# A change to a kernel

A Trainium2 kernel in raw Bass. Each change is traced through the code before it is run; then its result is given, and at the end why.

## The inputs

From the reference program:

~~~python
kernel_name = 'mk_cond_resid_d2_seqx_r4_274de9'
~~~

The reference program's inputs, by name, type and shape:

~~~text
x: float32 [4, 512, 512]
cond_2048: float32 [4, 512]
L0_cond_rms_weight: float32 [512]
L0_cond_Wk: float32 [512, 512]
L0_cond_Wo: float32 [512, 512]
L0_cond_ln_gamma: float32 [512]
L0_cond_ln_beta: float32 [512]
L1_cond_ada_w: float32 [512, 3072]
L1_cond_ada_b: float32 [3072]
L1_cond_qkv_w: float32 [512, 6144]
L1_cond_qkv_b: float32 [6144]
L1_cond_out_w: float32 [2048, 512]
L1_cond_out_b: float32 [512]
L1_cond_ffn_w1: float32 [512, 2048]
L1_cond_ffn_b1: float32 [2048]
L1_cond_ffn_w2: float32 [2048, 512]
L1_cond_ffn_b2: float32 [512]
~~~

## The kernel

This version passes the check below. Parts that the changes do not touch are left out, as marked.

~~~python
from contextlib import ExitStack
import concourse.bass as bass
from concourse import mybir
F32 = mybir.dt.float32
F32R = mybir.dt.float32r
ACT = mybir.ActivationFunctionType
ALU = mybir.AluOpType
AX_X = mybir.AxisListType.X
P = 128
B = 4
S = 512
D = 512
KT = D // P
TT = S // P
H = 16
DH = 128
HG = 4
G = H // HG
MLP = 2048
JG = MLP // 512
NBLK = 8
PB = S // NBLK // TT
SCALE = float(DH) ** -0.5
EPS = 1e-6
HI, LO = 0, 1
MQ, MK, MV, MO = 0, 1, 2, 3
PAIRS = ((HI, HI), (HI, LO), (LO, HI))
SLOTS = B * HG
def group_order(first, last):
    steps = [("X", 0, k) for k in range(KT)] if first else []
    steps += [("K", 0, 0, KT), ("Q", 0, 0, KT)] + [("V", 0, j) for j in range(TT)]
    steps += [("S", 0, t) for t in range(TT)]
    for n in range(SLOTS):
        b, more = n // HG, n < SLOTS - 1
        if more:
            steps += [("K", n + 1, 0, 4), ("C", n, 0), ("Q", n + 1, 0, 2), ("C", n, 1),
                      ("Q", n + 1, 2, 4), ("C", n, 2), ("C", n, 3)]
        else:
            steps += [("C", n, j) for j in range(TT)]
        if n % HG == 0 and n:
            steps += [("V", b, j) for j in range(TT)] + [("Y", b - 1, i) for i in range(TT)]
        if first and n % HG == 2 and b < B - 1:
            steps += [("X", b + 1, k) for k in range(KT)]
        if last and n >= SLOTS - 2:
            steps += [("X", n - SLOTS + 2, k) for k in range(KT)]
        if more:
            steps += [("D", n, 0), ("S", n + 1, 0), ("S", n + 1, 1), ("D", n, 1), ("D", n, 2),
                      ("S", n + 1, 2), ("S", n + 1, 3), ("D", n, 3)]
        else:
            steps += [("D", n, j) for j in range(TT)]
    return steps + [("Y", B - 1, i) for i in range(TT)]
def mlp_order():
    steps = [("H", 0, j) for j in range(4)]
    for u in range(B * JG):
        if u + 1 in (2, 3):
            steps += [("X", u + 1, k) for k in range(KT)]
        if u + 1 < B * JG:
            steps += [("H", u + 1, j) for j in range(4)]
        steps += [("Z", u, i) for i in range(TT)]
    return steps
def after(tiles, extra):
    out = []
    for t in tiles:
        out.append(t)
        out += extra.get(t, [])
    assert len(out) == len(tiles) + sum(map(len, extra.values()))
    return out
class Plan:
    def __init__(self, order):
        self.order = order
        self.done = []
        for s in order:
            if s[0] in "KQ":
                if s[3] == KT:
                    self.done.append((s[0], s[1]))
            elif s[0] == "D":
                if s[2] == TT - 1:
                    self.done.append(("O", s[1]))
            else:
                self.done.append(s)
        m_tiles = [t for t in self.done if t[0] in "XKQVOYZ"]
        self.at = {t: n for n, t in enumerate(m_tiles)}
        self.tiles = len(m_tiles)
        self.hi_at = {t: n for n, t in enumerate(t for t in m_tiles if t[0] not in "YZ")}
        self.his = len(self.hi_at)
        assert self.tiles % 4 == 0
FIRST, MIDDLE, LAST, MLP_PLAN = (Plan(group_order(True, False)), Plan(group_order(False, False)),
                                 Plan(group_order(False, True)), Plan(mlp_order()))
NS = SLOTS * TT
def plan_of(g):
    return MIDDLE if not isinstance(g, int) else FIRST if g == 0 else LAST if g == G - 1 else MIDDLE
def m_base(g):
    return 0 if isinstance(g, int) and g == 0 else MIDDLE.tiles * g + (FIRST.tiles - MIDDLE.tiles)
def hi_base(g):
    return 0 if isinstance(g, int) and g == 0 else MIDDLE.his * g + (FIRST.his - MIDDLE.his)
M_MLP = m_base(G - 1) + LAST.tiles
HI_MLP = hi_base(G - 1) + LAST.his
FIRST_EXTRA = {}
for _b in range(1, B):
    _p = _b - 1
    for _i in range(TT):
        FIRST_EXTRA[("V", _p, _i)] = [("sum", _b, _i)]
    if _p == 0:
        FIRST_EXTRA[("K", 1)] = [("aff", _b, 0)]
        FIRST_EXTRA[("Q", 1)] = [("aff", _b, 1)]
        FIRST_EXTRA[("O", 0)] = [("aff", _b, 2)]
        FIRST_EXTRA[("K", 2)] = [("aff", _b, 3)]
        FIRST_EXTRA[("O", 1)] = [("hat", _b, 0), ("hat", _b, 1)]
        FIRST_EXTRA[("K", 3)] = [("hat", _b, 2), ("hat", _b, 3)]
    else:
        for _i in range(TT):
            FIRST_EXTRA[("Y", _p - 1, _i)] = [("aff", _b, _i)]
        FIRST_EXTRA[("K", HG * _p + 2)] = [("hat", _b, 0), ("hat", _b, 1)]
        FIRST_EXTRA[("K", HG * _p + 3)] = [("hat", _b, 2), ("hat", _b, 3)]
LAST_EXTRA = {}
for _b in range(2):
    _n = HG * (_b + 1)
    LAST_EXTRA[("O", _n)] = [("res", _b, 0)]
    LAST_EXTRA[("K", _n + 2)] = [("res", _b, 1)]
    LAST_EXTRA[("O", _n + 1)] = [("res", _b, 2)]
    LAST_EXTRA[("K", _n + 3)] = [("res", _b, 3)]
    LAST_EXTRA[("O", _n + 2)] = [("hat", _b, 0), ("hat", _b, 1)]
    LAST_EXTRA[("K", _n + 4)] = [("hat", _b, 2), ("hat", _b, 3)]
MLP_EXTRA = {}
for _b in (2, 3):
    for _i in range(TT):
        MLP_EXTRA[("H", _b - 1, _i)] = [("res", _b, _i)]
        MLP_EXTRA[("Z", _b - 2, _i)] = [("hat", _b, _i)]
def build(nc, x, cond, rms_w, Wk, Wo, gamma, beta, ada_w, ada_b, qkv_w, qkv_b, out_w, out_b,
          ffn_w1, ffn_b1, ffn_w2, ffn_b2, out):
    ctx = ExitStack()
    with ctx:
        def sb(name, shape, dt=F32, stack=ctx):
            return stack.enter_context(nc.sbuf_tensor(name, shape, dt))
        def sem(name):
            return ctx.enter_context(nc.semaphore(name))
        x_mid = nc.dram_tensor("x_mid", (B, S, D), F32, kind="Internal").ap()
        xx_mid = nc.dram_tensor("xx_mid", (B, S, D), F32, kind="Internal").ap()
        xT_mid = [nc.dram_tensor(f"xT_mid{n}", (B, P, 2 * KT * S), F32, kind="Internal").ap() for n in range(2)]
        proj_mid = nc.dram_tensor("proj_mid", (B, D), F32, kind="Internal").ap()
        ada_mid = nc.dram_tensor("ada_mid", (B, 6 * D), F32, kind="Internal").ap()
        acc = sb("acc", [P, B * TT, D])
        W = sb("W", [P, 4, 2, 4, 512], F32R)
        raw = sb("raw", [P, 4, 512])
        prob = sb("prob", [P, TT, S])
        wide = sb("wide", [P, 2, D])
        proj = sb("proj", [P, D])
        ident = sb("ident", [P, P])
        cols = sb("cols", [P, 64])
        group_cols = sb("group_cols", [P, 12])
        ada_cols = sb("ada_cols", [P, 4, KT, B])
        neg_max = sb("neg_max", [P, TT])
        row_sum = sb("row_sum", [P, TT])
        row_inv = sb("row_inv", [P, TT])
        stats = sb("stats", [P, TT, 6])
        mean_var = sb("mean_var", [P, TT, 2])
        rstd = sb("rstd", [P, TT])
        minus_half = sb("minus_half", [P, TT])
        start = ExitStack()
        ada_raw = sb("ada_raw", [P, 4, KT, 512], stack=start)
        start.close()
        xT = sb("xT", [P, 2, 2, KT, S], F32R)
        start = ExitStack()
        WkT = sb("WkT", [P, KT, D], stack=start)
# ... lines 165 to 181 left out
        V = sb("V", [P, 2, TT, 512], F32R)
        probT = sb("probT", [P, 2, TT, S], F32R)
        later = ExitStack()
        O = sb("O", [P, 2, HG, S], F32R, stack=later)
        later.close()
        xx_in = sb("xx_in", [P, 2, TT, D])
        QK = sb("QK", [P, 2, 2, S], F32R)
        hid = [V, probT]
        cond_sb = proj[0:B, :]
        ps_s = ctx.enter_context(nc.psum_tensor("ps_s", [P, 2, 512], F32))
        ps_c = ctx.enter_context(nc.psum_tensor("ps_c", [P, 2, 512], F32))
        ps_m = ctx.enter_context(nc.psum_tensor("ps_m", [P, 4, 512], F32))
        adaT_bank = [ps_m[:, 3, :], ps_c[:, 0, :]]
        four = [ps_s[:, 0, :], ps_s[:, 1, :], ps_c[:, 0, :], ps_c[:, 1, :]]
        def f(ap):
            return ap.bitcast(F32)
        x_loaded = [sem(f"x_loaded{b}") for b in range(B)]
        small_loaded = sem("small_loaded")
# ... lines 200 to 236 left out
        ada_psum = sem("ada_psum")
        ada_sb = sem("ada_sb")
        adaT_psum = sem("adaT_psum")
        ada_cols_sb = sem("ada_cols_sb")
# ... lines 241 to 253 left out
        raw_loaded = sem("raw_loaded")
        raw_free = sem("raw_free")
        w_scaled = sem("w_scaled")
        w_hi = sem("w_hi")
        w_split = sem("w_split")
        m_done = sem("m_done")
        m_free = sem("m_free")
        hi_done = sem("hi_done")
        s_done = sem("s_done")
# ... lines 263 to 284 left out
        def rows(ap, b):
            return ap[b].rearrange("(p i) d -> p i d", i=TT)
        ada_v = ada_w.rearrange("(k p) (c n) -> c p k n", p=P, n=512)
        qkv_v = qkv_w.rearrange("(k p) (m g c) -> m g p k c", p=P, m=3, g=G)
        ow_v = out_w.rearrange("(g h p) n -> g p h n", g=G, p=P)
        w1_v = ffn_w1.rearrange("(k p) (g c) -> g p k c", p=P, g=JG)
        w2_v = ffn_w2.rearrange("(g h p) n -> g p h n", g=JG, p=P)
        def bcast(row, parts):
            return row.rearrange("(a n) -> a n", a=1).partition_broadcast(parts)
        def pick(view, g):
            if isinstance(g, int):
                return view[g]
            return view[bass.ds(g, 1)].rearrange("a p k c -> (a p) k c")
        def xT_tile(n):
            return f(xT[:, n].rearrange("p s k t -> p (s k t)"))
        def tiles(b):
            return slice(TT * b, TT * b + TT)
        FFN_AT = [(MV, MQ), (MK, MO), (MV, MQ), (MK, MO)]
        R_MLP = 4 * G
        first_raw = [raw, raw2, raw, raw2]
        ada_buf = [ada_raw[:, n] for n in range(4)] + [Wo_sb, WkT]
        def hat_tile(stage, b, i):
            if stage:
                return acc[:, TT * b + i, :]
            return (prob if b == 0 else raw)[:, i, :]
        block = ctx.enter_context(nc.Block())
        @block.sync
        def _(sp):
            def store_xT(n, b, m):
                sp.wait_ge(m_free, m)
                sp.dma_start(xT_mid[n][b], xT_tile(b % 2)).then_inc(xT_stored[b % 2], 16)
            def load_xT(src, b):
                sp.dma_start(xT_tile(b % 2), src[b]).then_inc(xT_loaded[b % 2], 16)
            def load_raw(src, g, r):
                sp.wait_ge(raw_free, r)
                sp.sem_inc(sp_waited, 1)
                sp.dma_start(raw[:, :, :], pick(src, g)).then_inc(raw_loaded, 16)
            def init_acc(b, row):
                for i in range(TT):
                    sp.dma_start(acc[:, TT * b + i, :], bcast(row, P)).then_inc(acc_init[b], 16)
# ... lines 325 to 344 left out
            for c in range(2, 6):
                if c == 4:
                    sp.wait_ge(raw_free, 1)
                    sp.wait_ge(raw_loaded, 32)
                    sp.dma_start(raw[:, :, :], pick(qkv_v[MQ], 0)).then_inc(raw_loaded, 16)
                sp.dma_start(ada_buf[c][:, :, :], ada_v[c]).then_inc(adaw_loaded[c], 16)
            def load_proj(b):
                sp.dma_start(proj[:, :], bcast(proj_mid[b], P)).then_inc(proj_loaded, 16)
# ... lines 353 to 355 left out
            load_proj(1)
            sp.wait_ge(raw_free, 2)
            sp.wait_ge(raw_loaded, 48)
            sp.dma_start(raw2[:, :, :], pick(ow_v, 0)).then_inc(raw_loaded, 16)
            for b in range(B):
# ... lines 361 to 365 left out
                if b == 0:
                    sp.wait_ge(ada_sb, 6)
                    sp.dma_start(ada_mid, ada[:, :]).then_inc(ada_stored, 16)
                sp.wait_ge(x_stored, 16 * (b + 1))
# ... lines 370 to 373 left out
            def group(g):
                plan, base = plan_of(g), m_base(g)
                last = plan is LAST
                def used(b):
                    sp.wait_ge(m_done, base + plan.at[("Q", HG * b + 3)] + 1)
                    sp.sem_inc(sp_waited, 1)
                if plan is not FIRST:
# ... lines 381 to 383 left out
                if last:
                    sp.wait_ge(ada_stored, 16)
                    for b in range(2):
                        sp.dma_start(wide[:, b, :], bcast(ada_mid[b, 2 * D:3 * D], P)).then_inc(wide_loaded[b], 16)
                    sp.wait_ge(raw_free, 4 * g + 4)
                    sp.dma_start(raw[:, :, :], rows(x_mid, 0)).then_inc(x_back, 16)
                    used(1)
# ... lines 391 to 412 left out
            def store_xx(b):
                sp.wait_ge(xx_done, TT * (b + 1))
                sp.dma_start(rows(xx_mid, b), raw[:, :, :]).then_inc(xx_stored, 16)
                sp.wait_ge(xx_stored, 16 * (b + 1))
            def load_gate(b, part):
                if part == 2:
                    sp.wait_ge(res_done, TT * (b - 1))
                elif b < 2:
                    sp.wait_ge(res_done, TT * B)
                else:
                    sp.wait_ge(fin_done, TT * (b - 1))
                sp.dma_start(wide[:, b % 2, :], bcast(ada_mid[b, part * D:(part + 1) * D], P)) \
                    .then_inc(wide_loaded[b % 2], 16)
# ... lines 426 to 429 left out
            for b in range(2):
                store_xT(1, b, m_base(G - 1) + LAST.at[("X", b, KT - 1)] + 1)
                init_acc(b, ffn_b2)
                if b == 0:
                    sp.wait_ge(raw_free, R_MLP + 2)
                    sp.dma_start(raw[:, :, :], rows(x_mid, 2)).then_inc(x_back, 16)
            store_xx(2)
# ... lines 437 to 467 left out
        def piece(mat, q):
            return (lambda t: t[:, :, P * q:P * q + P]) if mat in (MQ, MK) else (lambda t: t[:, q, :])
        @block.gpsimd
        def _(pool):
            step = [0]
            def link(ins):
                step[0] += 1
                ins.then_inc(const_step, 1)
                pool.wait_ge(const_step, step[0])
            def hold(semaphore, value):
                pool.wait_ge(semaphore, value)
                pool.sem_inc(pool_waited, 1)
# ... lines 480 to 495 left out
            def split(mat, dst, q, r, scale, src_of):
                at = piece(mat, q)
                src, hi, lo = at(src_of), at(W[:, dst, HI]), at(W[:, dst, LO])
                if scale != 1.0:
                    nc.gpsimd.tensor_scalar(src, src, scale, 1.0, ALU.mult, ALU.mult).then_inc(w_scaled, 1)
                    hold(w_scaled, r - 2 + q + 1)
                nc.gpsimd.tensor_scalar(hi, src, 1.0, 1.0, ALU.mult, ALU.mult).then_inc(w_hi, 1)
                hold(w_hi, 4 * r + q + 1)
                nc.gpsimd.tensor_tensor(lo, src, f(hi), ALU.subtract).then_inc(w_split, 1)
            def split_pieces(mat, dst, r, pieces=range(4), scale=1.0, wait=None, src=raw):
                for q in pieces:
                    if q == 0:
                        hold(raw_loaded, 16 * (r + 1))
                    if wait is not None:
                        wait(q)
                    split(mat, dst, q, r, scale, src)
                    if q == 3:
                        hold(w_split, 4 * (r + 1))
                        pool.sem_inc(raw_free, 1)
            def inverse_std(call):
                pool.wait_ge(var_ready, call + 1)
                nc.gpsimd.tensor_scalar(rstd[:, :], mean_var[:, :, 1], 1.0, EPS, ALU.mult, ALU.add).then_inc(var_eps, 1)
                pool.wait_ge(var_eps, call + 1)
                nc.gpsimd.tensor_tensor(rstd[:, :], rstd[:, :], minus_half[:, :], ALU.pow).then_inc(rstd_ready, 1)
            def add_beta(b):
                for i in range(TT):
                    pool.wait_ge(sum_done, TT * b + i + 1)
                    nc.gpsimd.tensor_tensor(acc[:, TT * b + i, :], acc[:, TT * b + i, :], wide[:, 1, :],
                                            ALU.add).then_inc(xb_done, 1)
            def add_xx(b):
                pool.wait_ge(x_back, 16 * (b + 1))
                for i in range(TT):
                    pool.wait_ge(res_done, TT * b + i + 1)
                    nc.gpsimd.tensor_tensor(raw[:, i, :], raw[:, i, :], acc[:, TT * b + i, :],
                                            ALU.add).then_inc(xx_done, 1)
# ... lines 531 to 542 left out
            def normalise(g, n):
                for t in range(TT):
                    hold(inv_done, NS * g + TT * n + t + 1)
                    nc.gpsimd.tensor_scalar(prob[:, t, :], prob[:, t, :], row_inv[:, t:t + 1], 1.0,
                                            ALU.mult, ALU.mult).then_inc(norm_done, 1)
            def group(g):
                plan, base = plan_of(g), m_base(g)
                last = plan is LAST
                def used(tile):
                    return lambda q: hold(m_done, base + plan.at[tile] + 1)
                def head_used(q):
                    hold(m_done, base + plan.at[("Q", 12 + q)] + 1)
                for n in range(SLOTS):
# ... lines 556 to 575 left out
                    elif n == 2:
                        split_pieces(MO, MO, 4 * g + 3, wait=lambda q: hold(m_done, base + 1))
                    if last and n in (7, 11):
                        add_xx(n // HG - 1)
                        inverse_std(2 * B + n // HG - 1)
                if last:
                    split_pieces(MO, MQ, 4 * g + 5, wait=lambda q: head_used(3))
                else:
                    split_pieces(MK, MK, 4 * g + 5, range(3, 4), wait=head_used)
# ... lines 585 to 589 left out
            for b in (2, 3):
                add_xx(b)
                inverse_std(2 * B + b)
            for jg in range(1, JG):
                split_pieces(MQ, FFN_AT[jg][0], R_MLP + 2 * jg,
                             wait=lambda q: pool.wait_ge(h_done, 4 * B * (jg - 1)) if jg > 1 else None)
                split_pieces(MO, FFN_AT[jg][1], R_MLP + 2 * jg + 1,
                             wait=lambda q: pool.wait_ge(m_done, M_MLP + MLP_PLAN.at[("Z", B * jg - B - 1, TT - 1)] + 1
                                                         if jg > 1 else M_MLP))
        def act_take(act, plan, m0, tile):
            act.wait_ge(m_done, m0 + plan.at[tile] + 1)
        @block.scalar
        def _(act):
# ... lines 603 to 613 left out
            def hi(dst, bank, bias):
                if bias is None:
                    nc.scalar.copy(dst, bank).then_inc(hi_done, 1)
                else:
                    nc.scalar.activation(dst, bank, ACT.Identity, bias=bias).then_inc(hi_done, 1)
            mods = [0]
            def modulate(stage, b, k, bank):
                if b >= 2 or stage:
                    act.wait_ge(xT_stored[b % 2], 16 * (b // 2 + 2 * stage))
                mods[0] += 1
                nc.scalar.activation(bank, bank, ACT.Identity, bias=ada_cols[:, 2 * stage, k, b:b + 1],
                                     scale=ada_cols[:, 2 * stage + 1, k, b:b + 1]).then_inc(x_mod, 1)
                act.wait_ge(x_mod, mods[0])
                hi(xT[:, b % 2, HI, k, :], bank, None)
            def group(g):
                plan, base = plan_of(g), m_base(g)
                if plan is not FIRST:
                    act.wait_ge(group_cols_set, g + 1)
                for tile in plan.done:
                    kind, n = tile[0], tile[1]
                    if tile in plan.hi_at:
                        act.wait_ge(m_done, base + plan.at[tile] + 1)
                    bank = ps_m[:, plan.at[tile] % 4, :] if tile in plan.at else None
                    h = n % HG
                    if tile == ("K", 0) and plan is FIRST:
                        act.wait_ge(group_cols_set, 1)
                    if kind == "X":
                        if plan is FIRST and n == 0 and tile[2] == 0:
                            act.wait_ge(ada_cols_sb, 2)
                        modulate(0 if plan is FIRST else 1, n, tile[2], bank)
                    elif kind == "K":
                        hi(QK[:, 1, HI, :], bank, group_cols[:, HG + h:HG + h + 1])
                    elif kind == "Q":
                        hi(QK[:, 0, HI, :], bank, group_cols[:, h:h + 1])
                    elif kind == "V":
                        hi(V[:, HI, tile[2], :], bank, None)
                    elif kind == "O":
                        if plan is FIRST and n == 0:
                            act.wait_ge(ada_stored, 16)
                        hi(O[:, HI, h, :], bank, group_cols[:, 2 * HG + h:2 * HG + h + 1])
                    elif kind == "S":
                        t = tile[2]
                        act.wait_ge(max_done, NS * g + TT * n + t + 1)
                        nc.scalar.activation(prob[:, t, :], ps_s[:, (TT * n + t) % 2, :], ACT.Exp,
                                             bias=neg_max[:, t:t + 1],
                                             accum_out=row_sum[:, t:t + 1]).then_inc(exp_done, 1)
                    elif kind == "C":
                        j = tile[2]
                        act.wait_ge(c_done, NS * g + TT * n + j + 1)
# ... lines 663 to 666 left out
            group(G - 1)
            for tile in MLP_PLAN.done:
                kind, u = tile[0], tile[1]
                if kind == "X":
                    act.wait_ge(m_done, M_MLP + MLP_PLAN.at[tile] + 1)
                    modulate(1, u, tile[2], ps_m[:, MLP_PLAN.at[tile] % 4, :])
                elif kind == "H":
                    j = tile[2]
                    n = 4 * u + j
# ... lines 676 to 682 left out
        def _(dve):
            count = [0]
            def link(ins):
                count[0] += 1
                ins.then_inc(dve_step, 1)
                dve.wait_ge(dve_step, count[0])
# ... lines 689 to 724 left out
                            r[:, 8:12].unsqueeze(2).to_broadcast([1, B, NBLK]), ALU.mult).then_inc(attn_row, 1)
            dve.wait_ge(attn_col, 1)
            link(v.tensor_copy(small[:, 5:6], ps_m[0:32, 1, 100:101]))
            v.tensor_scalar(small[:, 8:12], batch_mask[:, :], small[:, 5:6], None, ALU.mult).then_inc(attn_mask, 1)
            dve.wait_ge(att_psum, 1)
            dve.wait_ge(wT_psum, KT)
            v.tensor_copy(att_sb, ps_m[:, 1, 128:144]).then_inc(att_copied, 1)
            def add_ada(c):
                dve.wait_ge(ada_psum, c + 1)
                v.tensor_tensor(ada[:, 512 * c:512 * c + 512], ada[:, 512 * c:512 * c + 512],
                                four[c % 4][0:B, :], ALU.add).then_inc(ada_sb, 1)
            def ada_columns(half):
                dve.wait_ge(adaT_psum, half + 1)
                link(v.tensor_copy(ada_cols[:, 2 * half:2 * half + 2],
                                   adaT_bank[half][:, 0:32].rearrange("p (y k b) -> p y k b", y=2, k=KT)))
                v.tensor_scalar(ada_cols[:, 2 * half + 1], ada_cols[:, 2 * half + 1], 1.0, None,
                                ALU.add).then_inc(ada_cols_sb, 2 - half)
            def moments(src, i):
                link(v.bn_stats(stats[:, i, :], src))
                last = v.bn_aggr(mean_var[:, i, :], stats[:, i, :])
                if i < TT - 1:
                    link(last)
                else:
                    last.then_inc(var_ready, 1)
            def norm_step(stage, tile):
                kind, b, i = tile
                z, a = hat_tile(stage, b, i), acc[:, TT * b + i, :]
                mean, inv = mean_var[:, i, 0:1], rstd[:, i:i + 1]
                if kind == "sum":
                    if b == 0:
                        dve.wait_ge(proj_bc, 1)
                        src = ps_m[:, 0, :]
                    else:
                        if i == 0:
                            dve.wait_ge(proj_loaded, 16 * b)
                            if b == 1:
                                dve.wait_ge(raw_free, 4)
                            else:
                                dve.wait_ge(m_done, FIRST.at[("X", b - 1, KT - 1)] + 1)
                        src = proj[:, :]
                    v.tensor_tensor(z, a, src, ALU.add).then_inc(sum_done, 1)
                    dve.wait_ge(sum_done, TT * b + i + 1)
                    moments(z, i)
                elif kind == "aff":
                    if i == 0:
                        dve.wait_ge(rstd_ready, 2 * b + 1)
                        dve.wait_ge(affine_loaded, 32)
                    link(v.scalar_tensor_tensor(out=z, in0=z, scalar=mean, in1=wide[:, 0, :],
                                                op0=ALU.subtract, op1=ALU.mult))
                    dve.wait_ge(xb_done, TT * b + i + 1)
                    link(v.scalar_tensor_tensor(out=a, in0=z, scalar=inv, in1=a, op0=ALU.mult, op1=ALU.add))
                    if i == TT - 1:
                        dve.sem_inc(x_new, 1)
                    moments(a, i)
                elif kind == "res":
                    if i == 0:
                        dve.wait_ge(wide_loaded[b % 2], 16 * (b // 2 + 1))
                        dve.wait_ge(x_back, 16 * (b + 1))
                    link(v.tensor_tensor(a, a, wide[:, b % 2, :], ALU.mult))
                    v.tensor_tensor(a, a, raw[:, i, :], ALU.add).then_inc(res_done, 1)
                    dve.wait_ge(res_done, TT * b + i + 1)
                    moments(a, i)
                else:
                    if i == 0:
                        dve.wait_ge(rstd_ready, 2 * B + b + 1 if stage else 2 * b + 2)
                    if stage:
                        dve.wait_ge(xx_done, TT * b + i + 1)
                    v.tensor_scalar(z, a, mean, inv, ALU.subtract, ALU.mult).then_inc(hat_done, 1)
            dve.wait_ge(adab_loaded, 16)
            for kind in ("sum", "aff", "hat"):
                for i in range(TT):
                    norm_step(0, (kind, 0, i))
                if kind == "sum":
                    add_ada(0)
                    add_ada(1)
            ada_columns(0)
            def inverse(g, s):
                dve.wait_ge(exp_done, NS * g + s + 1)
                v.reciprocal(row_inv[:, s % TT:s % TT + 1], row_sum[:, s % TT:s % TT + 1]).then_inc(inv_done, 1)
            def lo(dst, hi_part, bank, bias):
                if bias is None:
                    v.tensor_tensor(dst, bank, f(hi_part), ALU.subtract).then_inc(m_free, 1)
                else:
                    v.scalar_tensor_tensor(out=dst, in0=bank, scalar=bias, in1=f(hi_part), op0=ALU.add,
                                           op1=ALU.subtract).then_inc(m_free, 1)
            def set_group_cols(g):
                at = slice(0, HG) if isinstance(g, int) and g == 0 else bass.ds(HG * g, HG)
                v.tensor_copy(group_cols[:, :].rearrange("p (m h) -> p m h", m=3),
                              cols[:, 0:3 * H].rearrange("p (m h) -> p m h", m=3)[:, :, at]) \
                    .then_inc(group_cols_set, 1)
                dve.wait_ge(group_cols_set, g + 1)
            def group(g):
                plan, base, his = plan_of(g), m_base(g), hi_base(g)
                extra = {FIRST: FIRST_EXTRA, LAST: LAST_EXTRA}.get(plan, {})
                set_group_cols(g)
                for tile in after(plan.done, extra):
                    kind, n = tile[0], tile[1]
                    bank = ps_m[:, plan.at[tile] % 4, :] if tile in plan.at else None
                    h = n % HG
                    if tile in plan.hi_at:
                        dve.wait_ge(hi_done, his + plan.hi_at[tile] + 1)
                    if kind == "X":
                        lo(xT[:, n % 2, LO, tile[2], :], xT[:, n % 2, HI, tile[2], :], bank, None)
                        if plan is FIRST and n == 0 and tile[2] == KT - 1:
                            add_ada(2)
                            add_ada(3)
                    elif kind == "K":
                        lo(QK[:, 1, LO, :], QK[:, 1, HI, :], bank, group_cols[:, HG + h:HG + h + 1])
                        if plan is FIRST and n == 0:
                            add_ada(4)
                            add_ada(5)
                    elif kind == "Q":
                        lo(QK[:, 0, LO, :], QK[:, 0, HI, :], bank, group_cols[:, h:h + 1])
                    elif kind == "V":
                        lo(V[:, LO, tile[2], :], V[:, HI, tile[2], :], bank, None)
                        if plan is FIRST and n == 0 and tile[2] == TT - 1:
                            ada_columns(1)
                    elif kind == "O":
                        lo(O[:, LO, h, :], O[:, HI, h, :], bank, group_cols[:, 2 * HG + h:2 * HG + h + 1])
                    elif kind == "Y":
                        at = TT * n + tile[2]
                        dve.wait_ge(m_done, base + plan.at[tile] + 1)
                        if plan is FIRST and tile[2] == 0:
                            dve.wait_ge(acc_init[n], 16 * TT)
                        v.tensor_tensor(acc[:, at, :], acc[:, at, :], bank, ALU.add).then_inc(m_free, 1)
                    elif kind == "S":
                        s = TT * n + tile[2]
                        dve.wait_ge(s_done, NS * g + s + 1)
                        v.tensor_reduce(neg_max[:, s % TT:s % TT + 1], ps_s[:, s % 2, :], axis=AX_X, op=ALU.max,
                                        negate=True).then_inc(max_done, 1)
                        if tile[2] >= 1:
                            inverse(g, s - 1)
                        if tile[2] == TT - 1:
                            inverse(g, s)
                    elif kind == "C":
                        j = tile[2]
                        dve.wait_ge(c_hi, NS * g + TT * n + j + 1)
                        v.tensor_tensor(probT[:, LO, j, :], ps_c[:, (TT * n + j) % 2, :], f(probT[:, HI, j, :]),
                                        ALU.subtract).then_inc(c_lo, 1)
                    else:
                        norm_step(0 if plan is FIRST else 1, tile)
            group(0)
            with dve.Fori(1, G - 1) as g:
                group(g)
            group(G - 1)
            for tile in after(MLP_PLAN.done, MLP_EXTRA):
                kind, u = tile[0], tile[1]
                bank = ps_m[:, MLP_PLAN.at[tile] % 4, :] if tile in MLP_PLAN.at else None
                if kind == "X":
                    dve.wait_ge(hi_done, HI_MLP + MLP_PLAN.hi_at[tile] + 1)
                    lo(xT[:, u % 2, LO, tile[2], :], xT[:, u % 2, HI, tile[2], :], bank, None)
                elif kind == "H":
                    j = tile[2]
                    n = 4 * u + j
# ... lines 879 to 881 left out
                    v.tensor_tensor(hid[u % 2][:, LO, j, :], prob[:, j, :], f(hid[u % 2][:, HI, j, :]),
                                    ALU.subtract).then_inc(h_lo, 1)
                elif kind == "Z":
                    b, i = u % B, tile[2]
                    a = acc[:, TT * b + i, :]
                    dve.wait_ge(m_done, M_MLP + MLP_PLAN.at[tile] + 1)
                    if u < B and i == 0:
                        dve.wait_ge(acc_init[b], 2 * 16 * TT)
                    v.tensor_tensor(a, a, bank, ALU.add).then_inc(m_free, 1)
                    if u >= B * JG - B:
                        dve.wait_ge(m_free, M_MLP + MLP_PLAN.at[tile] + 1)
                        if i == 0:
                            dve.wait_ge(wide_loaded[b % 2], 16 * (2 + b // 2 + 1))
# ... lines 895 to 900 left out
        def _(pe):
# ... lines 902 to 913 left out
            def transpose_weights(m):
                pe.wait_ge((wk_loaded, wo_loaded)[m], 16)
                for k in range(KT):
                    if m:
                        pe.wait_ge(wT_sb, k + 1)
                    for r in range(KT):
                        last = tr(four[k][:, P * r:P * r + P], (Wk_sb, Wo_sb)[m][:, r, P * k:P * k + P], ident[:, :])
                    last.then_inc(wT_psum, 1)
# ... lines 922 to 935 left out
            pe.wait_ge(attn_row, 1)
            mm(ps_m[0:32, 1, 100:101], small_row[:, 64:96], ones[:, 0:1], start=True, stop=True).then_inc(attn_col, 1)
            pe.wait_ge(attn_mask, 1)
            for k in range(KT):
                last = mm(ps_m[:, 1, 128 + B * k:128 + B * k + B], blocks[:, P * k:P * k + P], small[:, 8:12],
                          start=True, stop=True)
            last.then_inc(att_psum, 1)
            pe.wait_ge(att_copied, 1)
# ... lines 944 to 947 left out
            pe.wait_ge(proj_sb, 1)
            mm(ps_m[:, 0, :], ones[:, :], proj_rows[0:1, :], start=True, stop=True).then_inc(proj_bc, 1)
            def ada_chunk(c):
                pe.wait_ge(adaw_loaded[c], 16)
                if c >= 4:
                    pe.wait_ge(ada_sb, c - 3)
                for k in range(KT):
                    last = mm(four[c % 4][0:B, :], condT[:, k, :], ada_buf[c][:, k, :],
                              start=(k == 0), stop=(k == KT - 1))
                last.then_inc(ada_psum, 1)
            def ada_transpose(half):
                pe.wait_ge(ada_sb, 2 if half == 0 else 6)
                for y in range(2):
                    for k in range(KT):
                        at, part = 16 * y + B * k, 3 * half + y
                        last = tr(adaT_bank[half][:, at:at + B], ada[:, 512 * part + P * k:512 * part + P * k + P],
                                  ident[0:B, 0:B])
                last.then_inc(adaT_psum, 1)
            for c in range(3):
                ada_chunk(c)
            ada_transpose(0)
            ada_chunk(3)
            def product(out_ap, stationary, moving, k0, k1, last_k):
                for k in range(k0, k1):
                    for n, (a, c) in enumerate(PAIRS):
                        last = mm(out_ap, stationary(a, k), moving(c, k), start=(k == 0 and n == 0),
                                  stop=(k == last_k - 1 and n == len(PAIRS) - 1))
                return last
            def transpose_x(stage, b, k, bank):
                if k == 0:
                    pe.wait_ge(hat_done, TT * (B * stage + b + 1))
                for i in range(TT):
                    last = tr(bank[:, P * i:P * i + P], hat_tile(stage, b, i)[:, P * k:P * k + P], ident[:, :])
                last.then_inc(m_done, 1)
            def group(g):
                plan, base = plan_of(g), m_base(g)
                for s in plan.order:
                    kind, n = s[0], s[1]
                    b, h = n // HG, n % HG
                    xb = xT[:, (b if kind in "KQ" else n) % 2]
                    tile = ("O", n) if kind == "D" else (s[0], s[1]) if kind in "KQ" else s
                    if tile in plan.at:
                        m = plan.at[tile]
                        bank = ps_m[:, m % 4, :]
                        first = s[2] == 0 if kind in "KQD" else True
                        if first and m >= 4:
                            pe.wait_ge(m_free, base + m - 3)
                    if kind == "X":
                        if plan is FIRST and n == 0 and s[2] == 0:
                            pe.wait_ge(ada_cols_sb, 2)
                        transpose_x(0 if plan is FIRST else 1, n, s[2], bank)
                        if plan is FIRST and n == 0 and s[2] == KT - 1:
                            ada_chunk(4)
                            ada_chunk(5)
                    elif kind in "KQ":
                        if s[2] == 0 and h == 0 and kind == "K":
                            if plan is FIRST:
                                pe.wait_ge(m_free, plan.at[("X", b, KT - 1)] + 1)
                            else:
                                pe.wait_ge(xT_loaded[b % 2], 16 * (2 * (g - 1) + b // 2 + 1))
                        mat = MK if kind == "K" else MQ
                        if s[2] == 0 and b == 0:
                            pe.wait_ge(w_split, 16 * g + (4 if kind == "K" else 8) + h + 1)
                        last = product(bank, lambda a, k: W[:, mat, a, k, P * h:P * h + P],
                                       lambda c, k: xb[:, c, k, :], s[2], s[3], KT)
                        if s[3] == KT:
                            last.then_inc(m_done, 1)
                    elif kind == "V":
                        j = s[2]
                        product(bank, lambda a, k: xb[:, a, k, P * j:P * j + P],
                                lambda c, k: W[:, MV, c, k, :], 0, KT, KT).then_inc(m_done, 1)
                        if plan is FIRST and n == 0 and j == TT - 1:
                            ada_transpose(1)
                    elif kind == "Y":
                        i = s[2]
                        if i == 0:
                            pe.wait_ge(w_split, 16 * g + 16)
                            pe.wait_ge(m_free, base + plan.at[("O", HG * n + 3)] + 1)
                        product(bank, lambda a, k: O[:, a, k, P * i:P * i + P],
                                lambda c, k: W[:, MO, c, k, :], 0, HG, HG).then_inc(m_done, 1)
                    elif kind == "S":
                        t = s[2]
                        if t == 0:
                            pe.wait_ge(m_free, base + plan.at[("Q", n)] + 1)
                        if TT * n + t >= 2:
                            pe.wait_ge(exp_done, NS * g + TT * n + t - 1)
                        product(ps_s[:, (TT * n + t) % 2, :], lambda a, k: QK[:, 0, a, P * t:P * t + P],
                                lambda c, k: QK[:, 1, c, :], 0, 1, 1).then_inc(s_done, 1)
                    elif kind == "C":
                        j = s[2]
                        if j == 0:
                            if plan is FIRST and n == 0:
                                pe.wait_ge(ada_cols_sb, 3)
                            pe.wait_ge(norm_done, NS * g + TT * n + TT)
                        if TT * n + j >= 2:
                            pe.wait_ge(c_lo, NS * g + TT * n + j - 1)
                        for t in range(TT):
                            last = tr(ps_c[:, (TT * n + j) % 2, P * t:P * t + P], prob[:, t, P * j:P * j + P],
                                      ident[:, :])
                        last.then_inc(c_done, 1)
                    elif kind == "D":
                        j = s[2]
                        if j == 0 and h == 0:
                            pe.wait_ge(m_free, base + plan.at[("V", b, TT - 1)] + 1)
                        pe.wait_ge(c_lo, NS * g + TT * n + j + 1)
                        last = product(bank, lambda a, k: V[:, a, k, P * h:P * h + P],
                                       lambda c, k: probT[:, c, k, :], j, j + 1, TT)
                        if j == TT - 1:
                            last.then_inc(m_done, 1)
                pe.wait_ge(m_free, base + plan.tiles)
            group(0)
            with pe.Fori(1, G - 1) as g:
                group(g)
            group(G - 1)
            for s in MLP_PLAN.order:
                kind, u = s[0], s[1]
                b, jg = u % B, u // B
                if s in MLP_PLAN.at:
                    m = MLP_PLAN.at[s]
                    bank = ps_m[:, m % 4, :]
                    if m >= 4:
                        pe.wait_ge(m_free, M_MLP + m - 3)
                if kind == "X":
                    transpose_x(1, u, s[2], bank)
                elif kind == "H":
                    j = s[2]
                    n = 4 * u + j
                    w1 = FFN_AT[jg][0]
                    if j == 0 and u < 2:
                        pe.wait_ge(m_free, m_base(G - 1) + LAST.at[("X", u, KT - 1)] + 1)
                    elif j == 0 and u < B:
                        pe.wait_ge(m_free, M_MLP + MLP_PLAN.at[("X", u, KT - 1)] + 1)
                    elif j == 0:
                        pe.wait_ge(xT_loaded[b % 2], 16 * (2 * (G - 1) + 2 * (jg - 1) + b // 2 + 1))
                    if b == 0:
                        pe.wait_ge(w_split, 4 * (R_MLP + 2 * jg) + j + 1)
                    if n >= 4:
                        pe.wait_ge(gelu_done, n - 3)
                    product(four[j], lambda a, k: W[:, w1, a, k, P * j:P * j + P],
                            lambda c, k: xT[:, b % 2, c, k, :], 0, KT, KT).then_inc(h_done, 1)
                else:
                    i = s[2]
                    w2 = FFN_AT[jg][1]
                    if i == 0:
                        pe.wait_ge(h_lo, 4 * u + 4)
                        if b == 0:
                            pe.wait_ge(w_split, 4 * (R_MLP + 2 * jg + 2))
                    product(bank, lambda a, k: hid[u % 2][:, a, k, P * i:P * i + P],
                            lambda c, k: W[:, w2, c, k, :], 0, 4, 4).then_inc(m_done, 1)
_INS = ["x", "cond_2048", "L0_cond_rms_weight", "L0_cond_Wk", "L0_cond_Wo", "L0_cond_ln_gamma", "L0_cond_ln_beta",
        "L1_cond_ada_w", "L1_cond_ada_b", "L1_cond_qkv_w", "L1_cond_qkv_b", "L1_cond_out_w", "L1_cond_out_b",
        "L1_cond_ffn_w1", "L1_cond_ffn_b1", "L1_cond_ffn_w2", "L1_cond_ffn_b2"]
def kernel(**inputs):
# ... lines 1101 to 1106 left out
    for name in _INS:
        a = _np.ascontiguousarray(inputs[name])
        arrays[f"in_{name}"] = a
        args.append(nc.dram_tensor(f"in_{name}", a.shape, _mybir.dt.from_np(a.dtype), kind="ExternalInput").ap())
    out = nc.dram_tensor("out_0", (B, S, D), F32, kind="ExternalOutput").ap()
    build(nc, *args, out)
    r = _run(nc, [arrays], core_ids=[0])
    return r.results[0]["out_0"]
~~~

## The check

Each version is built for the chip and then run in the instruction-level simulator with its race detector on. The run must end, and the outputs must be finite and agree with the reference within bounds. A version can fail by a data race, a semaphore race, a deadlock, NaN or inf, wrong values, a read of memory that it has not written, or a refusal by the build. The simulator fills memory that was never written with NaN and refuses most reads of bytes that still belong to an earlier tile.

## Change 1, to the kernel above

~~~diff
--- before.py
+++ after.py
@@ -28,17 +28,18 @@
 SLOTS = B * HG
 def group_order(first, last):
     steps = [("X", 0, k) for k in range(KT)] if first else []
-    steps += [("K", 0, 0, KT), ("Q", 0, 0, KT)] + [("V", 0, j) for j in range(TT)]
-    steps += [("S", 0, t) for t in range(TT)]
+    steps += [("K", 0, 0, KT), ("V", 0, 0), ("V", 0, 1), ("Q", 0, 0, KT), ("V", 0, 2), ("S", 0, 0), ("S", 0, 1),
+              ("V", 0, 3), ("S", 0, 2), ("S", 0, 3)]
     for n in range(SLOTS):
         b, more = n // HG, n < SLOTS - 1
         if more:
             steps += [("K", n + 1, 0, 4), ("C", n, 0), ("Q", n + 1, 0, 2), ("C", n, 1),
                       ("Q", n + 1, 2, 4), ("C", n, 2), ("C", n, 3)]
         else:
-            steps += [("C", n, j) for j in range(TT)]
+            steps += [("Y", b, 0, 0, HG - 1), ("Y", b, 1, 0, HG - 1), ("C", n, 0), ("C", n, 1),
+                      ("Y", b, 2, 0, HG - 1), ("C", n, 2), ("C", n, 3)]
         if n % HG == 0 and n:
-            steps += [("V", b, j) for j in range(TT)] + [("Y", b - 1, i) for i in range(TT)]
+            steps += [("V", b, j) for j in range(TT)] + [("Y", b - 1, i, 0, HG) for i in range(TT)]
         if first and n % HG == 2 and b < B - 1:
             steps += [("X", b + 1, k) for k in range(KT)]
         if last and n >= SLOTS - 2:
@@ -48,15 +49,18 @@
                       ("S", n + 1, 2), ("S", n + 1, 3), ("D", n, 3)]
         else:
             steps += [("D", n, j) for j in range(TT)]
-    return steps + [("Y", B - 1, i) for i in range(TT)]
+    return (steps + [("Y", B - 1, i, HG - 1, HG) for i in range(TT - 1)] + [("Y", B - 1, TT - 1, 0, HG)])
 def mlp_order():
-    steps = [("H", 0, j) for j in range(4)]
-    for u in range(B * JG):
-        if u + 1 in (2, 3):
-            steps += [("X", u + 1, k) for k in range(KT)]
-        if u + 1 < B * JG:
-            steps += [("H", u + 1, j) for j in range(4)]
-        steps += [("Z", u, i) for i in range(TT)]
+    def h(u):
+        return [("H", u, j) for j in range(4)]
+    def x(b):
+        return [("X", b, k) for k in range(KT)]
+    def z(u, i0=0, i1=TT):
+        return [("Z", u, i) for i in range(i0, i1)]
+    steps = h(0) + h(1) + z(0) + x(2) + z(1, 0, 2) + h(2) + z(1, 2, 3) + x(3) + z(1, 3, 4) + z(2, 0, 2)
+    steps += h(3) + z(2, 2, 4)
+    for u in range(3, B * JG):
+        steps += (h(u + 1) if u + 1 < B * JG else []) + z(u)
     return steps
 def after(tiles, extra):
     out = []
@@ -73,6 +77,9 @@
             if s[0] in "KQ":
                 if s[3] == KT:
                     self.done.append((s[0], s[1]))
+            elif s[0] == "Y":
+                if s[4] == HG:
+                    self.done.append(s[:3])
             elif s[0] == "D":
                 if s[2] == TT - 1:
                     self.done.append(("O", s[1]))
@@ -98,8 +105,9 @@
 FIRST_EXTRA = {}
 for _b in range(1, B):
     _p = _b - 1
-    for _i in range(TT):
-        FIRST_EXTRA[("V", _p, _i)] = [("sum", _b, _i)]
+    for _i, _t in enumerate([("V", 0, 0), ("V", 0, 1), ("Q", 0), ("V", 0, 2)] if _p == 0 else
+                            [("V", _p, _j) for _j in range(TT)]):
+        FIRST_EXTRA[_t] = [("sum", _b, _i)]
     if _p == 0:
         FIRST_EXTRA[("K", 1)] = [("aff", _b, 0)]
         FIRST_EXTRA[("Q", 1)] = [("aff", _b, 1)]
@@ -122,10 +130,11 @@
     LAST_EXTRA[("O", _n + 2)] = [("hat", _b, 0), ("hat", _b, 1)]
     LAST_EXTRA[("K", _n + 4)] = [("hat", _b, 2), ("hat", _b, 3)]
 MLP_EXTRA = {}
-for _b in (2, 3):
-    for _i in range(TT):
-        MLP_EXTRA[("H", _b - 1, _i)] = [("res", _b, _i)]
-        MLP_EXTRA[("Z", _b - 2, _i)] = [("hat", _b, _i)]
+for _i in range(TT):
+    MLP_EXTRA[("H", 1, _i)] = [("res", 2, _i)]
+    MLP_EXTRA[(("Z", 1, 0), ("Z", 1, 1), ("H", 2, 0), ("H", 2, 1))[_i]] = [("res", 3, _i)]
+MLP_EXTRA[("Z", 0, 0)] = [("hat", 2, _i) for _i in range(TT)]
+MLP_EXTRA[("H", 2, 3)] = [("hat", 3, _i) for _i in range(TT)]
 def build(nc, x, cond, rms_w, Wk, Wo, gamma, beta, ada_w, ada_b, qkv_w, qkv_b, out_w, out_b,
           ffn_w1, ffn_b1, ffn_w2, ffn_b2, out):
     ctx = ExitStack()
@@ -758,7 +767,7 @@
                         if i == 0:
                             dve.wait_ge(proj_loaded, 16 * b)
                             if b == 1:
-                                dve.wait_ge(raw_free, 4)
+                                dve.wait_ge(raw_free, 3)
                             else:
                                 dve.wait_ge(m_done, FIRST.at[("X", b - 1, KT - 1)] + 1)
                         src = proj[:, :]
@@ -985,11 +994,11 @@
                     kind, n = s[0], s[1]
                     b, h = n // HG, n % HG
                     xb = xT[:, (b if kind in "KQ" else n) % 2]
-                    tile = ("O", n) if kind == "D" else (s[0], s[1]) if kind in "KQ" else s
+                    tile = ("O", n) if kind == "D" else s[:2] if kind in "KQ" else s[:3]
                     if tile in plan.at:
                         m = plan.at[tile]
                         bank = ps_m[:, m % 4, :]
-                        first = s[2] == 0 if kind in "KQD" else True
+                        first = s[2] == 0 if kind in "KQD" else s[3] == 0 if kind == "Y" else True
                         if first and m >= 4:
                             pe.wait_ge(m_free, base + m - 3)
                     if kind == "X":
@@ -1020,15 +1029,22 @@
                             ada_transpose(1)
                     elif kind == "Y":
                         i = s[2]
-                        if i == 0:
+                        if i == 0 and s[3] == 0:
                             pe.wait_ge(w_split, 16 * g + 16)
+                        if s[4] == HG:
                             pe.wait_ge(m_free, base + plan.at[("O", HG * n + 3)] + 1)
-                        product(bank, lambda a, k: O[:, a, k, P * i:P * i + P],
-                                lambda c, k: W[:, MO, c, k, :], 0, HG, HG).then_inc(m_done, 1)
+                        elif i == 0:
+                            pe.wait_ge(m_free, base + plan.at[("O", HG * n + 2)] + 1)
+                        last = product(bank, lambda a, k: O[:, a, k, P * i:P * i + P],
+                                       lambda c, k: W[:, MO, c, k, :], s[3], s[4], HG)
+                        if s[4] == HG:
+                            last.then_inc(m_done, 1)
                     elif kind == "S":
                         t = s[2]
                         if t == 0:
                             pe.wait_ge(m_free, base + plan.at[("Q", n)] + 1)
+                        if plan is FIRST and n == 0 and t == 0:
+                            pe.wait_ge(ada_sb, 6)
                         if TT * n + t >= 2:
                             pe.wait_ge(exp_done, NS * g + TT * n + t - 1)
                         product(ps_s[:, (TT * n + t) % 2, :], lambda a, k: QK[:, 0, a, P * t:P * t + P],
~~~

### Trace

1. The diff, hunk by hunk.
- `group_order` opening: K0, V0,0, V0,1, Q0, V0,2, S0, S1, V0,3, S2, S3. It touches `ps_m` banks, `ps_s`, `QK`, `V`.
- `group_order` last slot: for n=15, `Y` steps 0, 1, 2 with k range 0..3 are placed around the C steps. Y steps gain two fields, and the tail finishes Y0..Y2 with k=3 and issues Y3 whole.
- `mlp_order`: X(3), H(2), H(3) move relative to the Z tiles.
- `Plan`: a Y tile is recorded in `done` only at the step with `s[4] == HG`.
- `FIRST_EXTRA`: the sums of b=1 follow V0,0, V0,1, Q0, V0,2.
- `MLP_EXTRA`: new places for hat of b=2 and for res and hat of b=3.
- `norm_step`: `raw_free` 4 becomes 3.
- PE `group`: tile keys, `first` for Y, Y waits and k range, and a new wait `ada_sb >= 6` before S(0,0).

2. Tile counts. A MIDDLE group holds 16 K, 16 Q, 16 V, 16 O and 16 Y, which is 80. FIRST adds 16 X, giving 96. LAST adds 8 X (n=14 and n=15), giving 88. All are multiples of 4, so the assert holds. `m_base(3)` = 80*3 + 16 = 256.

3. Opening of FIRST. Done tiles: X 0..3, K0=4, V0,0=5, V0,1=6, Q0=7, V0,2=8, V0,3=9. K0 waits `m_free >= 1`, then `m_free >= 4` through the X wait; Q0 waits 4, V0,2 waits 5, V0,3 waits 6. Every such tile is issued earlier by PE. S(0,0) waits `m_free >= 8`, and Q0 has index 7. Satisfied by earlier work.

4. Can S(0,0) overwrite an unread ada chunk in `ps_s`? Chunks 4 and 5 land in `four[0]` and `four[1]`, the banks of S0 and S1. DVE reads them by `add_ada(4)`, `add_ada(5)` after K0, which brings `ada_sb` to 6. The new `pe.wait_ge(ada_sb, 6)` orders this. `ada_transpose(1)` writes `ps_c[:, 0, :]` after V0,3, and C(0,0) waits `ada_cols_sb >= 3`. Ordered.

5. Is `raw_free >= 3` enough for sum b=1? `hat_tile(0, 1, i)` is `raw[:, i, :]`. `first_raw = [raw, raw2, raw, raw2]` puts round 2 in `raw` and round 3 in `raw2`; `raw_free` reaches 3 when round 2 has been split. The printed load of round 3 goes to `raw2`. The sum comes after V0,0 on DVE, and `m_done` for V0,0 does not need it. The Q product needs `w_split >= 9`, from the Pool queue. No printed Pool wait of round 2 depends on this DVE sum, though the lines that issue it are left out. The extra keys all exist in `done`, so the assert in `after` holds.

6. Tail of a MIDDLE group, T=80. The end of `done` is K15=72, Q15=73, O14=74, O15=75, Y3,0..3=76..79. Banks: O15 3, Y0 0, Y1 1, Y2 2, Y3 3. Partial Y0 (m=76) waits `m_free >= base+73`, Y1 base+74, Y2 base+75; the last needs O14, already issued. The wait on `("O", 14)` also asks base+75. While Y0..Y2 stay open, only O15 in bank 3 is written in `ps_m`, so each open group keeps its bank. The Trainium skill's PSUM page says that `first_mm` clears the whole 2 KiB bank over the written quadrants, so separate banks are what keeps the sums. Y3 starts after O15 is freed: m=79 waits base+76. The final steps wait for O15. The start flag falls on k=0 only and the stop flag on k=3. MIDDLE drains.

7. Tail of FIRST, T=96. X(b+1) comes at n=2, 6, 10 only, so nothing lies between the partial Ys and O15. The indices shift by 16 and the result is the same.

8. Tail of LAST, T=88. The unchanged block reads `if last and n >= SLOTS - 2: steps += [("X", n - SLOTS + 2, k) ...]`, and it comes after the C block and before the D block. For n=15 the PE order is therefore: Y3,0 partial, Y3,1 partial, C0, C1, Y3,2 partial, C2, C3, X(1,0..3), D0..D3, Y finals. `Plan.done` places Y at its final step, so X(1,0..3)=79..82, O15=83, Y3,0..3=84..87.

9. What does partial Y3,0 wait for here? It has m=84, `first` is true through `s[3] == 0`, and the code issues `pe.wait_ge(m_free, base + m - 3)`, so `m_free >= 256+81 = 337`. That needs tiles 0..80 of the group freed, which includes X(1,0)=79 and X(1,1)=80.

10. Who raises `m_free`? Only DVE: `lo(...)` for X, K, Q, V, O and the add for Y, one each in `done` order. Each follows a PE `m_done` (directly or through `hi_done`). The tiles whose final step precedes Y3,0 partial in PE order are 0..78, with O14=78. The greatest possible `m_free` is then 256+79 = 335. X(1,0) is transposed by PE itself, later in its own stream, after the blocked wait. PE waits for 337 while the count stops at 335.

11. Could another path supply the two missing increments? The PE `group` and DVE `group` bodies are printed whole, and neither C, S nor the LAST extras touch `m_free`. Extras bump `res_done`, `hat_done`, `var_ready`, `dve_step`. If the wait were absent, X(1,1..3) in banks 0, 1, 2 would also clobber the open Y sums, but the wait stops the stream first. The place is reached on every schedule, as a straight-line step of `group(G - 1)`.

12. MLP part, briefly. Order: H0, H1, Z0, X2, Z1,0..1, H2, Z1,2, X3, Z1,3, Z2,0..1, H3, Z2,2..3. hat 2 follows Z0,0 on DVE and comes before X2. hat 3 follows H2,3 and comes before X3. res 3 starts after Z1,0, when hat 2 has already read `mean_var` and `rstd`. H2 reuses `hid[0]` after Z0, and H3 reuses `hid[1]` after Z1,3. The keys in `MLP_EXTRA` are distinct. Part of the gelu waits is left out, and this stretch lies behind the stall.

13. Weighing. The FIRST reorder, the `raw_free` value and the MIDDLE tail hold on the printed lines. The LAST tail holds a certain circular wait: PE at Y3,0 needs `m_free` 337, while X(1,0) and X(1,1) sit behind it in the same PE stream. The forecast is a hang in group G-1, with PE stopped and every engine behind it starved.

Verdict before the run: it deadlocks (chance of passing: 3 in 100).

### Result

The version deadlocked.

~~~text
DeadlockException: Deadlock detected!
simulate(): machine quiescent with 27 timeline(s) still parked — deadlock:
  core 0 I-12238: parked on SemWait { wait: SyncWait { sync_type: semaphore, id: 175, ant_name: Some("m_free"), wait_mode: sem_ge_imm, wait_value: Some(337), wait_reg: None }, receive_overhead_ns: 12 }
  core 0 I-1689: parked on SemWait { wait: SyncWait { sync_type: semaphore, id: 191, ant_name: Some("res_done"), wait_mode: sem_ge_imm, wait_value: Some(9), wait_reg: None }, receive_overhead_ns: 35 }
  core 0 I-256: parked on SemWait { wait: SyncWait { sync_type: semaphore, id: 175, ant_name: Some("m_free"), wait_mode: sem_ge_imm, wait_value: Some(339), wait_reg: None }, receive_overhead_ns: 0 }
  core 0 I-3392: parked on SemWait { wait: SyncWait { sync_type: semaphore, id: 182, ant_name: Some("c_done"), wait_mode: sem_ge_imm, wait_value: Some(253), wait_reg: None }, receive_overhead_ns: 8 }
[cut]
~~~

## Trying a fix

Step 9 found it: I-12238 is the PE wait `m_free >= 337`, before partial Y(3,0), m=84, while X(1,0) and X(1,1) follow in PE order. I-256 waits for 339, the value for storing X(1,3). The message is cut. Moving X(1) ahead of the partials supplies both increments and keeps the early products.

~~~diff
--- before.py
+++ after.py
@@ -37,4 +37,6 @@
                       ("Q", n + 1, 2, 4), ("C", n, 2), ("C", n, 3)]
         else:
+            if last:
+                steps += [("X", 1, k) for k in range(KT)]
             steps += [("Y", b, 0, 0, HG - 1), ("Y", b, 1, 0, HG - 1), ("C", n, 0), ("C", n, 1),
                       ("Y", b, 2, 0, HG - 1), ("C", n, 2), ("C", n, 3)]
@@ -43,5 +45,5 @@
         if first and n % HG == 2 and b < B - 1:
             steps += [("X", b + 1, k) for k in range(KT)]
-        if last and n >= SLOTS - 2:
+        if last and n == SLOTS - 2:
             steps += [("X", n - SLOTS + 2, k) for k in range(KT)]
         if more:
~~~

X(1) keeps indices 79 to 82 and O15 keeps 83, so no count moves. The partial Ys now wait only for tiles already issued, and only O15 in bank 3 is written while they are open. `hat` of b=1 ends after K12, and Q15, the last reader of `xT[:, 1]`, precedes X(1). The main risk is the reordered MLP, never reached so far and partly left out; its printed waits look satisfiable. Chance of passing: 85 in 100.

The patched version passed the check.

The run confirms that the tail of `group(G - 1)` and the reordered MLP finish in this check; the patched version was not run on a chip. The patch cures the fault and keeps the partial Ys. It gives up the place of `X(1)` between the C and D steps. "Only O15 in bank 3 is written" holds within `ps_m`; the C steps write `ps_c`. Interleaving `X(1, 0..3)` with the partials would also meet the bank waits if partial Y0 comes after `X(1, 1)`, Y1 after `X(1, 2)` and Y2 after `X(1, 3)`; that order was not run.

## Why change 1 failed

The rule comes from the code: a wait in one in-order stream may not need increments that depend on that stream's later work. The kernel before the change issued the Y steps of b = 3 only after `X(1, 0..3)` and O15. A chip would hang too: the semaphore wait is unsatisfiable, a hang cause named by the Trainium skill's page on debugging hangs.

The trace in hindsight. The forecast was right, and by the right cause. Steps 8 to 10 decided it, and they hold. Step 11's count of what a missing wait would do also holds: `X(1, 1..3)` are tiles 80, 81, 82, in banks 0, 1, 2. Step 7's "nothing lies between" holds only for tiles in `ps_m`: C steps lie between the partial Ys and O15. Steps 5 and 12 leaned partly on left-out lines, the Pool's first rounds and the gelu waits. The patched version keeps the FIRST opening, `raw_free` 3 and the MLP order, so its pass settles those doubts for the check only.

To carry over. When a tile is opened early but numbered by its completion, recompute its bank wait in every plan variant, and check that each lower-numbered tile the wait counts is issued before the opening step in the same engine's stream.
